# A change to a kernel

A Trainium2 kernel in Tile. Each change is traced through the code before it is run; then its result is given, and at the end why.

## The inputs

From the reference program:

~~~python
kernel_name = 'mk_macaron_d1_jaxref_r8_ae60fc'
_drawn_inputs = setup_inputs
def setup_inputs(seed: int=0):
    np.random.seed(seed)
    _w = jnp.asarray
    def _L0_attn_setup():
        import jax, jax.numpy as jnp
        import numpy as np
        DIM = 128
        DIM_HEAD = 16
        HEADS = 8
        EPS = 1e-05
        def rms_norm(x, gamma):
            n = jnp.sqrt(jnp.sum(x * x, axis=-1, keepdims=True))
            return gamma * (x / jnp.maximum(n, 1e-12)) * x.shape[-1] ** 0.5
        def second_taylor_expansion(x):
            d = x.shape[-1]
            x0 = jnp.ones(x.shape[:-1] + (1,), dtype=x.dtype)
            x2 = jnp.einsum('...i,...j->...ij', x, x) * 0.5 ** 0.5
            x2 = x2.reshape(x.shape[:-1] + (d * d,))
            return jnp.concatenate([x0, x, x2], axis=-1)
        key = jax.random.key(seed)
        ks = jax.random.split(key, 4)
        b, n = (4, 1024)
        dim_inner = DIM_HEAD * HEADS
        x = jax.random.normal(ks[0], (b, n, DIM), dtype=jnp.float32)
        gamma = jnp.ones((DIM,), dtype=jnp.float32)
        w_q = jax.random.normal(ks[1], (DIM, dim_inner), dtype=jnp.float32) * DIM ** (-0.5)
        w_kv = jax.random.normal(ks[2], (DIM, dim_inner * 2), dtype=jnp.float32) * DIM ** (-0.5)
        w_out = jax.random.normal(ks[3], (dim_inner, DIM), dtype=jnp.float32) * dim_inner ** (-0.5)
        return {'x': x, 'gamma': gamma, 'w_q': w_q, 'w_kv': w_kv, 'w_out': w_out}
    _L0_attn_in = _L0_attn_setup()
    def _L0_ffn_setup():
        import jax, jax.numpy as jnp
        import numpy as np
        D, H, O, E, TOPK = (128, 512, 128, 8, 2)
        B, L = (2, 256)
        ROUTE_SCALE = 1.0
        key = jax.random.key(seed)
        ks = jax.random.split(key, 7)
        gb = float(np.sqrt(6.0 / (E + D)))
        return {'x': jax.random.normal(ks[0], (B, L, D), dtype=jnp.float32), 'gate_w': jax.random.uniform(ks[1], (E, D), jnp.float32, -gb, gb), 'gate_b': jnp.zeros((E,), jnp.float32), 'w1': jax.random.normal(ks[2], (E, D, H), jnp.float32) * 0.02, 'b1': jnp.zeros((E, H), jnp.float32), 'w2': jax.random.normal(ks[3], (E, H, O), jnp.float32) * 0.02, 'b2': jnp.zeros((E, O), jnp.float32)}
    _L0_ffn_in = _L0_ffn_setup()
    _d = {'L0_attn_x': _L0_attn_in['x'], 'L0_attn_gamma': _L0_attn_in['gamma'], 'L0_attn_w_q': _L0_attn_in['w_q'], 'L0_attn_w_kv': _L0_attn_in['w_kv'], 'L0_attn_w_out': _L0_attn_in['w_out'], 'L0_ffn_gate_w': _L0_ffn_in['gate_w'], 'L0_ffn_gate_b': _L0_ffn_in['gate_b'], 'L0_ffn_w1': _L0_ffn_in['w1'], 'L0_ffn_b1': _L0_ffn_in['b1'], 'L0_ffn_w2': _L0_ffn_in['w2'], 'L0_ffn_b2': _L0_ffn_in['b2']}
    _x0 = _d['L0_attn_x']
    _d['L0_attn_x'] = jax.random.normal(jax.random.fold_in(jax.random.key(seed), 1), (8, 512, 128), dtype=_x0.dtype)
    del _x0
    return _d
def setup_inputs(seed=0):
    import zlib
    import numpy as np
    out = dict(_drawn_inputs(seed))
    spreads = {'L0_attn_gamma': (1.0, 0.2),
     'L0_ffn_gate_b': (0.0, 0.8),
     'L0_ffn_b1': (0.0, 0.49),
     'L0_ffn_b2': (0.0, 0.1)}
    factors = {}
    for name, (base, spread) in spreads.items():
        noise = np.random.default_rng([zlib.crc32(name.encode()), seed]).standard_normal(out[name].shape)
        drawn = base * np.exp(spread * noise) if base else spread * noise
        out[name] = jnp.asarray(drawn.astype(out[name].dtype))
    for name, factor in factors.items():
        out[name] = (out[name] * factor).astype(out[name].dtype)
    return out
~~~

## The kernel

This version passes the check below. Parts that the changes do not touch are left out, as marked.

~~~python
from contextlib import ExitStack
from itertools import chain
import concourse.bass as bass
import concourse.tile as tile
from concourse import mybir
from concourse.masks import make_identity
from concourse._compat import with_exitstack
F32 = mybir.dt.float32
I32 = mybir.dt.int32
AF = mybir.ActivationFunctionType
ALU = mybir.AluOpType
AX = mybir.AxisListType
PSUM = bass.MemoryType.PSUM
P = 128
HEADS = 8
DH = 16
SLOT = 32
NS = 4
E = 8
LN_EPS = 1e-5
NORM_MIN = 1e-12
# ... lines 22 to 28 stand in the diff
    nc = tc.nc
    B, S, D = x.shape
# ... lines 31 to 37 stand in the diff
    prep = ctx.enter_context(tc.tile_pool(name="prep", bufs=2))
    work = ctx.enter_context(tc.tile_pool(name="work", bufs=2))
    small = ctx.enter_context(tc.tile_pool(name="small", bufs=3))
    ps_big = ctx.enter_context(tc.tile_pool(name="ps_big", bufs=2, space=PSUM))
    ps_acc = ctx.enter_context(tc.tile_pool(name="ps_acc", bufs=2, space=PSUM))
    ps_mis = ctx.enter_context(tc.tile_pool(name="ps_mis", bufs=2, space=PSUM))
    def psum_misc(name):
        return ps_mis.tile([P, S], F32, tag="mis", name=name)
    def row(t, b):
        return t[b].rearrange("(p t) d -> p t d", t=T)
    x_all = const.tile([P, B * T, D], F32, name="x_all")
    xs = [x_all[:, bass.ts(b, T), :] for b in range(B)]
    gwT = const.tile([P, E], F32, name="gwT")
    gb = const.tile([P, 1, E], F32, name="gb")
    b1s = const.tile([P, E, NC], F32, name="b1s")
    b2rows = const.tile([Q, D], F32, name="b2rows")
    gam = const.tile([P, 1], F32, name="gam")
    wq_raw = const.tile([P, HEADS * DH], F32, name="wq_raw")
    wkv_raw = const.tile([P, 2 * HEADS * DH], F32, name="wkv_raw")
    wo = const.tile([P, D], F32, name="wo")
    nc.sync.dma_start(xs[0], row(x, 0))
# ... lines 59 to 62 left out
    nc.scalar.dma_start(b2rows[0 : E * NC : NC, :], b2)
    for b in range(1, B):
        nc.sync.dma_start(xs[b], row(x, b))
# ... lines 66 to 71 left out
    all_ones = const.tile([P, P], F32, name="all_ones")
    nc.gpsimd.memset(all_ones, 1.0)
    below = const.tile([P, P], F32, name="below")
    nc.gpsimd.affine_select(out=below, in_=all_ones, compare_op=ALU.is_gt, fill=0.0, base=0, pattern=[[1, P]], channel_multiplier=-1)
    region = const.tile([P, 1, E], F32, name="region")
    for e in range(E):
        nc.gpsimd.memset(region[:, :, e : e + 1], float(e * CAP))
    iota_n = const.tile([P, NT], F32, name="iota_n")
    iota_i = const.tile([P, NT], I32, name="iota_i")
    nc.gpsimd.iota(iota_i, pattern=[[1, NT]], base=0, channel_multiplier=0)
    nc.vector.tensor_copy(iota_n, iota_i)
    before = const.tile([Q, Q], F32, name="before")
    qi = const.tile([Q, 3], I32, name="qi")
    qf = const.tile([Q, 3], F32, name="qf")
    nc.gpsimd.iota(qi[:, 0:1], pattern=[[0, 1]], base=0, channel_multiplier=1)
    nc.vector.tensor_scalar(qi[:, 1:2], qi[:, 0:1], NC.bit_length() - 1, None, ALU.arith_shift_right)
    nc.vector.tensor_scalar(qi[:, 2:3], qi[:, 0:1], NC - 1, None, ALU.bitwise_and)
# ... lines 89 to 91 left out
    qe = const.tile([Q, Q], I32, name="qe")
    nc.gpsimd.iota(qe, pattern=[[1, Q]], base=0, channel_multiplier=0)
    nc.vector.tensor_scalar(qe, qe, NC.bit_length() - 1, None, ALU.arith_shift_right)
    nc.vector.tensor_copy(before, qe)
    nc.vector.tensor_scalar(before, before, qf[:, 1:2], lead, ALU.is_gt, ALU.mult)
    chunk_of = const.tile([Q, NC, NT], F32, name="chunk_of")
    for c in range(NC):
        nc.vector.tensor_scalar(chunk_of[:, c, :], iota_n[0:Q], 0.0, float(c), ALU.mult, ALU.add)
    nc.vector.tensor_scalar(chunk_of, chunk_of, qf[:, 2:3], None, ALU.is_equal)
    last = const.tile([Q, 1], F32, name="last")
    nc.vector.tensor_scalar(last, qf[:, 1:2], float(E), None, ALU.is_equal)
    spare = const.tile([Q, 1], F32, name="spare")
    nc.vector.tensor_scalar(spare, last, 4.0 * NT, None, ALU.mult)
    which = const.tile([Q, 3], F32, name="which")
    nc.vector.tensor_scalar(which[:, 0:1], qf[:, 1:2], lead, None, ALU.mult)
    nc.vector.scalar_tensor_tensor(which[:, 0:1], last, -float(E), which[:, 0:1], ALU.mult, ALU.add)
    nc.vector.tensor_scalar(which[:, 1:2], qf[:, 1:2], float(CAP), None, ALU.mult)
    nc.vector.tensor_copy(which[:, 2:3], lead)
    steps = const.tile([1, 2 * NT], F32, name="steps")
    nc.vector.memset(steps, 0.0)
    nc.vector.tensor_scalar(steps[:, NT : 2 * NT], iota_n[0:1], float(N), None, ALU.mult)
    b1T32 = const.tile([Q, P], F32, name="b1T32")
    def last_on(engine):
        return next(i for i in reversed(nc.cur_bb.bb.instructions) if i.engine == engine)
    def apart(key, i):
# ... lines 117 to 124 stand in the diff
    yrows = [const.tile([P, 2, B * T], I32, name=f"yrows{i}") for i in range(2)]
    gates = [const.tile([P, 2, B * T], F32, name=f"gates{i}") for i in range(2)]
    runs = {}
    for n in (1, 2):
# ... lines 129 to 140 stand in the diff
        out=count4, in_=count4, compare_op=ALU.not_equal, fill=float(S), base=-DH, pattern=[[-SLOT, NS]], channel_multiplier=1
    )
    count = const.tile([P, 1], F32, name="count")
    nc.vector.tensor_reduce(count, count4, AX.X, ALU.add)
    order = const.tile([P, 1, E], F32, name="order")
    for e in range(E):
        nc.gpsimd.memset(order[:, :, e : e + 1], float(E - e))
    ones = const.tile([P, 1], F32, name="ones")
    nc.gpsimd.memset(ones, 1.0)
    vs = [const.tile([P, T, HEADS, SLOT], F32, name=f"v{i}") for i in range(3)]
    for v in vs:
        nc.gpsimd.memset(v, 0.0)
        nc.gpsimd.memset(v[:, :, :, DH : DH + 1], 1.0)
    gam_k = const.tile([P, 1], F32, name="gam_k")
    gam_q = const.tile([P, 1], F32, name="gam_q")
    wq = const.tile([P, 2, NS, 2, DH], F32, name="wq")
    wk = const.tile([P, HEADS * DH], F32, name="wk")
# ... lines 158 to 161 left out
    def attention_weights():
        nc.vector.tensor_scalar(gam_k, gam, float(D) ** 0.5, None, ALU.mult)
        nc.vector.tensor_scalar(gam_q, gam_k, float(DH) ** -0.5, None, ALU.mult)
# ... lines 165 to 167 left out
        for k in range(2):
            nc.vector.tensor_scalar(wq[:, k, :, k, :], raw_q[:, :, k, :], gam_q, None, ALU.mult)
            nc.vector.tensor_scalar(wvs[:, k, :, 0:DH], raw_v[:, :, k, :], gam_k, None, ALU.mult)
        nc.vector.tensor_scalar(wk, wkv_raw[:, 0:nk], gam_k, None, ALU.mult)
        nc.vector.tensor_scalar(wv, wkv_raw[:, nk : 2 * nk], gam_k, None, ALU.mult)
    pb1 = psum_misc("pb1")
    nc.tensor.transpose(pb1[0 : E * NC, 0:P], b1s.rearrange("p e c -> p (e c)"), ident)
    nc.vector.memset(b1T32, 0.0)
    nc.vector.tensor_copy(b1T32[0 : E * NC, :], pb1[0 : E * NC, 0:P])
    def rsqrt(v, C, name):
        half = small.tile([P, C], I32, tag="rs_half", name=f"rh_{name}")
        nc.vector.tensor_scalar(half, v.bitcast(I32), 1, None, ALU.logical_shift_right)
        seed = small.tile([P, C], I32, tag="rs_seed", name=f"rs_{name}")
        nc.vector.tensor_scalar(seed, half, -1.0, RSQRT_SEED, ALU.mult, ALU.add)
        y = seed.bitcast(F32)
        for i in range(3):
            t = small.tile([P, C], F32, tag="rs_t", name=f"rt_{name}_{i}")
            nc.vector.scalar_tensor_tensor(t, y, -0.5, y, ALU.mult, ALU.mult)
            nc.vector.tensor_tensor(t, t, v, ALU.mult)
            nxt = small.tile([P, C], F32, tag=f"rs_y{i}", name=f"ry_{name}_{i}")
            nc.vector.scalar_tensor_tensor(nxt, t, 1.5, y, ALU.add, ALU.mult)
            y = nxt
        return y
    def normed(xt, C, rms, name):
        stats = small.tile([P, C, 6], F32, tag="stats", name=f"st_{name}")
# ... lines 193 to 200 stand in the diff
        r = rsqrt(v, C, f"{name}l")
        if rms:
            n2 = small.tile([P, C], F32, tag="n2", name=f"n2_{name}")
# ... lines 204 to 218 stand in the diff
        for t in range(T):
            nc.tensor.transpose(pt[:, bass.ts(t, P)], xn[:, T * b + t, :], ident)
        xnT = prep.tile([P, S], F32, tag="xnT", name=f"xnT_{name}_{b}", bufs=3)
        nc.scalar.copy(xnT, pt)
        return xnT
    class Route:
        def __init__(self, b, n, second):
# ... lines 226 to 237 stand in the diff
                    nc.tensor.matmul(pl[:, bass.ts(i * T + t, E)], lhsT=xnT[i][:, bass.ts(t, P)], rhs=gwT, start=True, stop=True)
            def bc(a):
                return a.unsqueeze(2).to_broadcast([P, C, E])
            def new(tag, shape=(P, C, E)):
                return small.tile(list(shape), F32, tag=tag, name=f"{tag}_{name}")
            lg = new("lg")
            nc.vector.tensor_tensor(lg, pl[:, 0 : C * E].rearrange("p (t e) -> p t e", e=E), gb.to_broadcast([P, C, E]), ALU.add)
            m = new("m", (P, C))
# ... lines 246 to 251 stand in the diff
            nc.vector.tensor_reduce(sm, ex, AX.X, ALU.add)
            rs = new("rsm", (P, C))
            nc.vector.reciprocal(rs, sm)
            pr = new("pr")
            nc.vector.tensor_tensor(pr, ex, bc(rs), ALU.mult)
            chose, gate = choices[s][:, :, cols], gates[s][:, :, cols]
            def first_max(p, k):
                w = chose[:, k]
                nc.vector.tensor_reduce(gate[:, k], p, AX.X, ALU.max)
                nc.vector.tensor_tensor(w, p, bc(gate[:, k]), ALU.is_equal)
                nc.vector.tensor_tensor(w, w, order.to_broadcast([P, C, E]), ALU.mult)
                top = new(f"top{k}", (P, C))
                nc.vector.tensor_reduce(top, w, AX.X, ALU.max)
# ... lines 265 to 270 stand in the diff
            )
            two = first_max(rest, 1)
            nc.vector.tensor_scalar(gate, gate, 0.5, None, ALU.mult)
            yield
            took = new("took", (P, E, C))
            nc.vector.tensor_tensor(took.rearrange("p e t -> p t e"), one, two, ALU.add)
            upto = new("upto", (P, E, C))
            nc.vector.tensor_tensor_scan(
                upto.rearrange("p e t -> p (e t)"), runs[n], took.rearrange("p e t -> p (e t)"), 0.0, ALU.mult, ALU.add
# ... lines 280 to 290 stand in the diff
            nc.vector.tensor_tensor(both, chose, place.unsqueeze(1).to_broadcast([P, 2, C, E]), ALU.mult)
            nc.vector.tensor_reduce(at[s][:, :, cols], both, AX.X, ALU.add)
            nc.vector.tensor_copy(rows[s][:, :, cols], at[s][:, :, cols])
            yield
# ... lines 295 to 320 stand in the diff
            nt = small.tile([Q, 1], F32, tag="nt", name=f"nt_{name}")
# ... lines 322 to 327 stand in the diff
            nc.vector.tensor_tensor(hi, lo, nt, ALU.add)
            take = small.tile([Q, NT], F32, tag="take", name=f"take_{name}")
            nc.vector.tensor_scalar(take, iota_n[0:Q], lo, None, ALU.is_ge)
            nc.vector.scalar_tensor_tensor(take, iota_n[0:Q], hi, take, ALU.is_lt, ALU.mult)
            take4 = small.tile([Q, NC, NT], F32, tag="take4", name=f"take4_{name}")
            nc.vector.tensor_tensor(take4, chunk_of, take.unsqueeze(1).to_broadcast([Q, NC, NT]), ALU.mult)
            ev = small.tile([Q, 2], F32, tag="ev", name=f"ev_{name}")
# ... lines 335 to 355 stand in the diff
            nc.vector.tensor_scalar(n8, pc[:, 0:E], float(N - 1), None, ALU.add)
            nc.vector.tensor_scalar(n8, n8, N.bit_length() - 1, None, ALU.arith_shift_right)
            t8 = small.tile([P, E], F32, tag="t8", name=f"t8_{name}")
            nc.vector.tensor_copy(t8, n8)
            upto = small.tile([P, E], F32, tag="upto", name=f"upto_{name}")
            nc.vector.tensor_tensor_scan(upto, t8, t8, 0.0, ALU.add, ALU.bypass)
# ... lines 362 to 377 stand in the diff
            w1t = work.tile([P, H], F32, tag="w1t", name=f"w1t_{name}", bufs=4)
# ... lines 379 to 385 stand in the diff
        def turn(self, j):
            name = f"{self.name}_{j}"
            pt = psum_misc(f"pt_{name}")
            for u in range(N // P):
                nc.tensor.transpose(pt[:, bass.ts(u, P)], self.x[j][:, u, :], ident)
            self.xT[j] = work.tile([P, N], F32, tag="xT", name=f"xT_{name}", bufs=3)
            nc.vector.tensor_copy(self.xT[j], pt[:, 0:N])
        def first(self, j):
            name = f"{self.name}_{j}"
            self.h[j] = []
            for c in range(NC):
                if c == 0:
                    ph = ps_big.tile([P, NC, N], F32, tag="big", name=f"ph_{name}")
                nc.tensor.matmul(ph[:, c], lhsT=self.w[j][0][:, bass.ts(c, P)], rhs=self.xT[j], start=True, stop=True)
                h = work.tile([P, N], F32, tag="h", name=f"h_{name}_{c}", bufs=10)
                bias = self.bias[:, c, j : j + 1]
                if c % 2 == 0:
                    nc.scalar.activation(h, ph[:, c], AF.Relu, bias=bias)
                else:
                    nc.vector.tensor_scalar(h, ph[:, c], bias, 0.0, ALU.add, ALU.max)
                self.h[j].append(h)
        def second(self, j):
            name = f"{self.name}_{j}"
            py = ps_acc.tile([P, N], F32, tag="acc", name=f"py_{name}")
            for c in range(NC):
                nc.tensor.matmul(py, lhsT=self.w[j][1][:, c, :], rhs=self.h[j][c], start=(c == 0), stop=(c == NC - 1))
            self.yT[j] = work.tile([P, N], F32, tag="yT", name=f"yT_{name}", bufs=3)
            nc.scalar.activation(self.yT[j], py, AF.Identity, bias=self.bias[:, NC, j : j + 1])
        def back(self, j):
            name = f"{self.name}_{j}"
            pb = psum_misc(f"py_{name}")
            for u in range(N // P):
# ... lines 418 to 437 stand in the diff
        def prep(self):
            name = self.name
            xnT = transposed(self.xn, self.at, name)
            yield
            self.q = []
            for k in range(3):
                w = wk if k == 2 else wq[:, k].rearrange("p s k d -> p (s k d)")
                pq = psum_misc(f"pq_{name}_{k}")
                nc.tensor.matmul(pq, lhsT=w, rhs=xnT, start=True, stop=True)
                t = prep.tile([P, S], F32, tag=f"q{k}", name=f"q{k}_{name}")
                nc.scalar.copy(t, pq)
                self.q.append(t)
                if k == 1:
                    yield
            yield
            self.v = vs[self.b % 3]
            pv = psum_misc(f"pv_{name}")
            for t in range(T):
                nc.tensor.matmul(pv[:, bass.ts(t, P)], lhsT=xnT[:, bass.ts(t, P)], rhs=wv, start=True, stop=True)
            nc.vector.tensor_copy(
                self.v.rearrange("p t h s -> p (t h) s")[:, :, 0:DH], pv.rearrange("p (n d) -> p n d", d=DH)
            )
            xsum = small.tile([P, 1], F32, tag="xsum", name=f"xsum_{name}")
            nc.vector.tensor_reduce(xsum, xnT, AX.X, ALU.add)
            pc = psum_misc(f"pc_{name}")
            for k in range(2):
                nc.tensor.matmul(pc[:, k : k + 1], lhsT=wvs[:, k].rearrange("p s d -> p (s d)"), rhs=xsum, start=True, stop=True)
            self.sums = small.tile([P, 2], F32, tag="sums", name=f"sums_{name}")
            nc.vector.tensor_scalar(self.sums, pc[:, 0:2], count, None, ALU.add)
            self.late, self.av = [], {}
            self.o = work.tile([P, T, HEADS, DH], F32, tag="on", name=f"on_{name}")
            yield
        def step(self, i):
            k, t = divmod(i, T)
            name = f"{self.name}_{i}"
            pss = []
            for j in range(NS):
                if j % 2 == 0:
                    ps = ps_big.tile([P, 2, S], F32, tag="big", name=f"ps_{name}_{j}")
                    pss.append(ps)
                rows = bass.ts(j, SLOT)
                nc.tensor.matmul(ps[:, j % 2], lhsT=self.q[2][rows, bass.ts(t, P)], rhs=self.q[k][rows, :], start=True, stop=True)
            ws = []
            for j in range(2):
                w = work.tile([P, 2, S], F32, tag="w", name=f"w_{name}_{j}", bufs=6)
                if j == 1 and t == T - 1:
                    s1 = work.tile([P, 2, S], F32, tag="s1", name=f"s1_{name}")
                    nc.vector.tensor_scalar(s1, pss[j], 1.0, None, ALU.add)
                    nc.vector.tensor_tensor(w, s1, s1, ALU.mult)
                else:
                    nc.scalar.activation(w, pss[j], AF.Square, bias=ones)
                ws.append(w)
            if t == 0:
                self.av[k] = ps_acc.tile([P, S], F32, tag="acc", name=f"pav_{name}")
            self.run_late()
            def values():
                for j in range(NS):
                    nc.tensor.matmul(
                        self.av[k][bass.ts(j, SLOT), :], lhsT=self.v[:, t, 2 * j + k, :], rhs=ws[j // 2][:, j % 2], start=(t == 0), stop=(t == T - 1)
# ... lines 497 to 499 left out
            self.late.append(values)
        def run_late(self):
            self.late = [n for f in self.late if (n := f())]
        def divided(self, k):
            name = f"{self.name}_{k}"
            o = work.tile([P, S], F32, tag="o", name=f"o_{name}")
            nc.scalar.activation(o, self.av[k], AF.Identity, bias=self.sums[:, k : k + 1])
            pd = psum_misc(f"pd_{name}")
            for t in range(T):
                nc.tensor.transpose(pd[:, bass.ts(t, P)], o[:, bass.ts(t, P)], ident)
            pd = pd.rearrange("p (t s d) -> p t s d", t=T, s=NS)
            d = small.tile([P, T, NS], F32, tag="d", name=f"d_{name}")
            nc.vector.tensor_scalar(d, pd[:, :, :, DH], 2.0 * DEN_MIN, None, ALU.max)
            nc.vector.reciprocal(d, d)
            nc.vector.tensor_tensor(
                self.o.rearrange("p t (s k) d -> p t s k d", k=2)[:, :, :, k, :],
                pd[:, :, :, 0:DH],
                d.unsqueeze(3).to_broadcast([P, T, NS, DH]),
                ALU.mult,
            )
        def tail(self):
            self.run_late()
            yield
            self.run_late()
            yield
            pt = psum_misc(f"po_t_{self.name}")
            for t in range(T):
                nc.tensor.transpose(pt[:, bass.ts(t, P)], self.o[:, t].rearrange("p h d -> p (h d)"), ident)
            oT = work.tile([P, S], F32, tag="oT", name=f"oT_{self.name}")
            nc.scalar.copy(oT, pt)
            yield
            po = psum_misc(f"po_{self.name}")
            for t in range(T):
                nc.tensor.matmul(po[:, bass.ts(t, P)], lhsT=oT[:, bass.ts(t, P)], rhs=wo, start=True, stop=True)
            xt = xs[self.b].rearrange("p t d -> p (t d)")
            nc.vector.tensor_tensor(xt, po, xt, ALU.add)
            yield
    def gathered(b, s):
        y = work.tile([P, T, 2, D], F32, tag="yk", name=f"yk_{s}_{b}", bufs=3)
# ... lines 539 to 545 stand in the diff
        for t in range(T):
            for k in range(2):
                xt = xs[b][:, t, :]
# ... lines 549 to 597 stand in the diff
    L0_attn_w_q,
    L0_attn_w_kv,
    L0_attn_w_out,
    L0_ffn_gate_w,
    L0_ffn_gate_b,
    L0_ffn_w1,
    L0_ffn_b1,
    L0_ffn_w2,
    L0_ffn_b2,
):
    import numpy as np
    import concourse.bacc as bacc
    from concourse.bass_utils import run_bass_kernel_spmd
    b1 = np.asarray(L0_ffn_b1)
    ins = {
        "x": L0_attn_x,
        "gamma": L0_attn_gamma,
# ... lines 615 to 626 left out
    for name, a in ins.items():
        a = np.ascontiguousarray(a)
        arrays[f"in_{name}_dram"] = a
        args.append(nc.dram_tensor(f"in_{name}_dram", a.shape, mybir.dt.from_np(a.dtype), kind="ExternalInput").ap())
    args.append(nc.dram_tensor("out_0_dram", arrays["in_x_dram"].shape, F32, kind="ExternalOutput").ap())
# ... lines 632 to 635 left out
~~~

## The check

Each version is built for the chip and then run in the instruction-level simulator with its race detector on. The run must end, and the outputs must be finite and agree with the reference within bounds. A version can fail by a data race, a semaphore race, a deadlock, NaN or inf, wrong values, a read of memory that it has not written, or a refusal by the build. The simulator fills memory that was never written with NaN and refuses most reads of bytes that still belong to an earlier tile. Tile gives a tile its slot at its first write; tiles of one tag take their slots in the order in which the code first writes them, while other ready work may be reordered; a deadlock over slots is found when the kernel is built.

## Change 1, to the kernel above

~~~diff
--- before.py
+++ after.py
@@ -22,7 +22,7 @@
 DEN_MIN = 1e-5
 RSQRT_SEED = float(0x5F3759DF)
 N = 256
-CAP = 4096 + N
+GROUPS = 2
 STEPS = 8
 @with_exitstack
 def macaron_kernel(ctx: ExitStack, tc: tile.TileContext, x, gamma, w_q, w_kv, w_out, gate_wT, gate_b, w1, b1T, w2, b2, out):
@@ -31,7 +31,10 @@
     H = w1.shape[2]
     T = S // P
     NC = H // P
-    NT = (2 * B * S + E * (N - 1)) // N
+    GB = B // GROUPS
+    GT = GB * T
+    NT = (2 * GB * S + E * (N - 1)) // N
+    CAP = GB * S + N
     Q = E * NC + 1
     ROWS = E * CAP + N
     const = ctx.enter_context(tc.tile_pool(name="const", bufs=1))
@@ -117,8 +120,8 @@
         tc.declare_no_dep(i.ins, group=key, reason="rows of their own")
         tc.add_to_no_dep_group(key, i.ins)
     dram = ctx.enter_context(tc.tile_pool(name="dram", bufs=1, space=bass.MemoryType.DRAM))
-    xg = [dram.tile([ROWS, D], F32, name=f"xg{i}") for i in range(2)]
-    yg = [dram.tile([NT * N, D], F32, name=f"yg{i}") for i in range(2)]
+    xg = [[dram.tile([ROWS, D], F32, name=f"xg{i}_{g}") for g in range(GROUPS)] for i in range(2)]
+    yg = [[dram.tile([NT * N, D], F32, name=f"yg{i}_{g}") for g in range(GROUPS)] for i in range(2)]
     choices = [const.tile([P, 2, B * T, E], F32, name=f"choices{i}") for i in range(2)]
     at = [const.tile([P, 2, B * T], F32, name=f"at{i}") for i in range(2)]
     rows = [const.tile([P, 2, B * T], I32, name=f"rows{i}") for i in range(2)]
@@ -129,12 +132,13 @@
         runs[n] = const.tile([P, E * n * T], F32, name=f"runs{n}")
         nc.gpsimd.memset(runs[n], 1.0)
         nc.gpsimd.memset(runs[n][:, 0 : E * n * T : n * T], 0.0)
-    counts = [[const.tile([P, E], F32, name=f"counts{i}_{b}") for b in range(B + 1)] for i in range(2)]
+    counts = [[[const.tile([P, E], F32, name=f"counts{i}_{g}_{b}") for b in range(GB + 1)] for g in range(GROUPS)] for i in range(2)]
     nil = const.tile([P, N // P, D], F32, name="nil")
     nc.gpsimd.memset(nil, 0.0)
     for i in range(2):
-        nc.gpsimd.memset(counts[i][0], 0.0)
-        apart(f"scatter{i}", nc.scalar.dma_start(xg[i][E * CAP : E * CAP + N].rearrange("(p u) d -> p u d", p=P), nil))
+        for g in range(GROUPS):
+            nc.gpsimd.memset(counts[i][g][0], 0.0)
+            apart(f"scatter{i}_{g}", nc.scalar.dma_start(xg[i][g][E * CAP : E * CAP + N].rearrange("(p u) d -> p u d", p=P), nil))
     count4 = const.tile([P, NS], F32, name="count4")
     nc.gpsimd.memset(count4, 0.0)
     nc.gpsimd.affine_select(
@@ -193,8 +197,9 @@
         mv = small.tile([P, C, 2], F32, tag="mv", name=f"mv_{name}")
         for t in range(C):
             nc.vector.bn_stats(stats[:, t, :], xt[:, t, :])
-        for t in range(C):
             nc.vector.bn_aggr(mv[:, t, :], stats[:, t, :])
+            if t % T == T - 1:
+                yield
         mean, var = mv[:, :, 0], mv[:, :, 1]
         v = small.tile([P, C], F32, tag="veps", name=f"ve_{name}")
         nc.vector.tensor_scalar(v, var, LN_EPS, None, ALU.add)
@@ -204,15 +209,19 @@
             nc.vector.scalar_tensor_tensor(n2, r, float(D), r, ALU.mult, ALU.mult)
             nc.vector.tensor_tensor(n2, n2, var, ALU.mult)
             nc.vector.tensor_scalar(n2, n2, NORM_MIN * NORM_MIN, None, ALU.max)
+            yield
             rn = rsqrt(n2, C, f"{name}r")
             both = small.tile([P, C], F32, tag="both", name=f"rb_{name}")
             nc.vector.tensor_tensor(both, r, rn, ALU.mult)
             r = both
         off = small.tile([P, C], F32, tag="off", name=f"off_{name}")
         nc.vector.scalar_tensor_tensor(off, mean, -1.0, r, ALU.mult, ALU.mult)
+        yield
         xn = prep.tile([P, C, D], F32, tag=f"xn{C}" if rms else "xr", name=f"xn_{name}", bufs=2 if rms else 4)
         for t in range(C):
             nc.scalar.activation(xn[:, t, :], xt[:, t, :], AF.Identity, bias=off[:, t : t + 1], scale=r[:, t : t + 1])
+            if t % 2 == 1:
+                yield
         return xn
     def transposed(xn, b, name):
         pt = psum_misc(f"pt_{name}_{b}")
@@ -226,12 +235,15 @@
             self.b, self.n, self.s, self.name = b, n, int(second), f"f{int(second)}_{b}"
         def prep(self):
             name, b, n, s = self.name, self.b, self.n, self.s
+            g, c = divmod(b, GB)
+            count = counts[s][g]
             C = n * T
             cols = slice(b * T, b * T + C)
-            xn = normed(x_all[:, cols, :], C, False, name)
-            yield
-            xnT = [transposed(xn, i, name) for i in range(n)]
-            yield
+            xn = yield from normed(x_all[:, cols, :], C, False, name)
+            xnT = []
+            for i in range(n):
+                xnT.append(transposed(xn, i, name))
+                yield
             pl = psum_misc(f"pl_{name}")
             for i in range(n):
                 for t in range(T):
@@ -246,6 +258,7 @@
             nc.vector.tensor_reduce(m, lg, AX.X, ALU.max)
             nc.vector.tensor_tensor(lg, lg, bc(m), ALU.subtract)
             ex = new("ex")
+            yield
             nc.scalar.activation(ex, lg, AF.Exp)
             yield
             sm = new("sm", (P, C))
@@ -265,6 +278,7 @@
                 nc.vector.tensor_tensor(w, w, bc(top), ALU.is_equal)
                 return w
             one = first_max(pr, 0)
+            yield
             rest = new("rest")
             nc.vector.scalar_tensor_tensor(
                 rest.rearrange("p t e -> p (t e)"), one.rearrange("p t e -> p (t e)"), -2.0, pr.rearrange("p t e -> p (t e)"), ALU.mult, ALU.add
@@ -280,11 +294,13 @@
             )
             prior = new("prior", (P, E, C))
             nc.vector.tensor_tensor(prior, upto, took, ALU.subtract)
-            nc.vector.tensor_tensor(counts[s][b + n], counts[s][b], upto[:, :, C - 1], ALU.add)
+            nc.vector.tensor_tensor(count[c + n], count[c], upto[:, :, C - 1], ALU.add)
+            yield
             pp = psum_misc(f"pp_{name}")[:, 0 : C * E]
             nc.tensor.matmul(pp, lhsT=below, rhs=took.rearrange("p e t -> p (e t)"), start=True, stop=False)
             nc.tensor.matmul(pp, lhsT=all_ones, rhs=prior.rearrange("p e t -> p (e t)"), start=False, stop=False)
-            nc.tensor.matmul(pp, lhsT=all_ones, rhs=counts[s][b].unsqueeze(2).to_broadcast([P, E, C]), start=False, stop=True)
+            nc.tensor.matmul(pp, lhsT=all_ones, rhs=count[c].unsqueeze(2).to_broadcast([P, E, C]), start=False, stop=True)
+            yield
             place = new("place")
             nc.vector.tensor_tensor(place, pp.rearrange("p (e t) -> p t e", e=E), region.to_broadcast([P, C, E]), ALU.add)
             both = new("sel", (P, 2, C, E))
@@ -295,26 +311,29 @@
             for t in range(C):
                 for k in range(2):
                     i = nc.gpsimd.indirect_dma_start(
-                        xg[s], bass.IndirectOffsetOnAxis(rows[s][:, k, b * T + t : b * T + t + 1], 0), xn[:, t, :], None
+                        xg[s][g], bass.IndirectOffsetOnAxis(rows[s][:, k, b * T + t : b * T + t + 1], 0), xn[:, t, :], None
                     )
-                    apart(f"scatter{s}", i)
-                if t % T == T - 1:
+                    apart(f"scatter{s}_{g}", i)
+                if t % 2 == 1:
                     yield
     class Tiles:
-        def __init__(self, second):
-            self.s = int(second)
-            self.name = f"t{self.s}"
+        def __init__(self, second, g):
+            self.s, self.g = int(second), g
+            self.name = f"t{self.s}_{g}"
+            self.x, self.w, self.xT, self.h, self.yT = {}, {}, {}, {}, {}
         def plan(self):
-            s, name = self.s, self.name
+            s, g, name = self.s, self.g, self.name
+            count = counts[s][g][GB]
             crep = small.tile([P, Q], F32, tag="crep", name=f"crep_{name}")
             nc.vector.memset(crep, 0.0)
             nc.vector.tensor_copy(
-                crep[:, 0 : E * NC].rearrange("p (e c) -> p e c", c=NC), counts[s][B].unsqueeze(2).to_broadcast([P, E, NC])
+                crep[:, 0 : E * NC].rearrange("p (e c) -> p e c", c=NC), count.unsqueeze(2).to_broadcast([P, E, NC])
             )
             pc = psum_misc(f"pc_{name}")
-            nc.tensor.matmul(pc[:, 0:E], lhsT=all_ones, rhs=counts[s][B], start=True, stop=True)
+            nc.tensor.matmul(pc[:, 0:E], lhsT=all_ones, rhs=count, start=True, stop=True)
             pn = psum_misc(f"pn_{name}")
             nc.tensor.matmul(pn[0:Q, 0:1], lhsT=crep, rhs=ones, start=True, stop=True)
+            yield
             ni = small.tile([Q, 1], I32, tag="ni", name=f"ni_{name}")
             nc.vector.tensor_scalar(ni, pn[0:Q, 0:1], float(N - 1), None, ALU.add)
             nc.vector.tensor_scalar(ni, ni, N.bit_length() - 1, None, ALU.arith_shift_right)
@@ -322,6 +341,7 @@
             nc.vector.tensor_tensor(nt, ni, spare, ALU.add)
             px = psum_misc(f"px_{name}")
             nc.tensor.matmul(px[0:Q, 0:1], lhsT=before, rhs=nt, start=True, stop=True)
+            yield
             lo = small.tile([Q, 1], F32, tag="lo", name=f"lo_{name}")
             nc.vector.tensor_copy(lo, px[0:Q, 0:1])
             hi = small.tile([Q, 1], F32, tag="hi", name=f"hi_{name}")
@@ -335,21 +355,25 @@
             nc.vector.tensor_copy(ev[:, 0:1], which[:, 0:1])
             nc.vector.scalar_tensor_tensor(ev[:, 1:2], lo, -float(N), which[:, 1:2], ALU.mult, ALU.add)
             nc.vector.tensor_tensor(ev[:, 1:2], ev[:, 1:2], which[:, 2:3], ALU.mult)
+            yield
             pe = psum_misc(f"pe_{name}")
             nc.tensor.matmul(pe[0:1, 0:NT], lhsT=ev[:, 0:1], rhs=take, start=True, stop=True)
             nc.tensor.matmul(pe[0:1, NT : 2 * NT], lhsT=ev[:, 1:2], rhs=take, start=True, stop=True)
+            yield
             self.regs = prep.tile([1, 2 * NT], I32, tag="regs", name=f"regs_{name}")
             nc.vector.tensor_tensor(self.regs, pe[0:1, 0 : 2 * NT], steps, ALU.add)
             nc.vector.tensor_scalar(self.regs[:, NT:], self.regs[:, NT:], float(E * CAP), None, ALU.min)
             ends = prep.tile([1, E], I32, tag="ends", name=f"ends_{name}")
             nc.vector.tensor_tensor(ends, pc[0:1, 0:E], region[0:1, 0, :], ALU.add)
             for e in range(E):
-                r = nc.scalar.value_load(ends[0:1, e : e + 1], min_val=0, max_val=ROWS - N)
-                i = nc.scalar.dma_start(xg[s][bass.ds(r, N)].rearrange("(p u) d -> p u d", p=P), nil)
-                apart(f"scatter{s}", i)
+                r = nc.sync.value_load(ends[0:1, e : e + 1], min_val=0, max_val=ROWS - N)
+                i = nc.sync.dma_start(xg[s][g][bass.ds(r, N)].rearrange("(p u) d -> p u d", p=P), nil)
+                apart(f"scatter{s}_{g}", i)
+            yield
             pb = psum_misc(f"pb_{name}")
             nc.tensor.matmul(pb[:, 0 : NC * NT], lhsT=b1T32, rhs=take4.rearrange("q c n -> q (c n)"), start=True, stop=True)
             nc.tensor.matmul(pb[:, NC * NT : (NC + 1) * NT], lhsT=b2rows, rhs=take, start=True, stop=True)
+            yield
             self.bias = prep.tile([P, NC + 1, NT], F32, tag="bias", name=f"bias_{name}")
             nc.vector.tensor_copy(self.bias, pb[:, 0 : (NC + 1) * NT].rearrange("p (c n) -> p c n", n=NT))
             n8 = small.tile([P, E], I32, tag="n8", name=f"n8_{name}")
@@ -362,16 +386,16 @@
             nc.vector.tensor_tensor(upto, upto, t8, ALU.subtract)
             shift = small.tile([P, E], F32, tag="shift", name=f"shift_{name}")
             nc.vector.scalar_tensor_tensor(shift, upto, float(N), region[:, 0, :], ALU.mult, ALU.subtract)
-            moved = work.tile([P, B * 2 * T, E], F32, tag="moved", name=f"moved_{name}", bufs=1)
+            yield
+            cols = slice(g * GT, (g + 1) * GT)
+            moved = work.tile([P, 2, GT, E], F32, tag="moved", name=f"moved_{name}", bufs=1)
             nc.vector.tensor_tensor(
-                moved, choices[s].rearrange("p k t e -> p (k t) e"), shift.unsqueeze(1).to_broadcast([P, B * 2 * T, E]), ALU.mult
+                moved, choices[s][:, :, cols], shift.unsqueeze(1).unsqueeze(1).to_broadcast([P, 2, GT, E]), ALU.mult
             )
-            by = small.tile([P, B * 2 * T], F32, tag="by", name=f"by_{name}")
+            by = small.tile([P, 2, GT], F32, tag="by", name=f"by_{name}")
             nc.vector.tensor_reduce(by, moved, AX.X, ALU.add)
-            nc.vector.tensor_tensor(
-                yrows[s].rearrange("p k t -> p (k t)"), by, at[s].rearrange("p k t -> p (k t)"), ALU.add
-            )
-            self.x, self.w, self.xT, self.h, self.yT = {}, {}, {}, {}, {}
+            nc.vector.tensor_tensor(yrows[s][:, :, cols], by, at[s][:, :, cols], ALU.add)
+            yield
         def load(self, j):
             name = f"{self.name}_{j}"
             e = nc.sync.value_load(self.regs[0:1, j : j + 1], min_val=0, max_val=E - 1)
@@ -379,7 +403,7 @@
             nc.sync.dma_start(w1t, w1[bass.ds(e, 1)].rearrange("one p h -> p (one h)"))
             self.x[j] = work.tile([P, N // P, D], F32, tag="xt", name=f"xt_{name}", bufs=4)
             r = nc.sync.value_load(self.regs[0:1, NT + j : NT + j + 1], min_val=0, max_val=E * CAP)
-            nc.sync.dma_start(self.x[j], xg[self.s][bass.ds(r, N)].rearrange("(p u) d -> p u d", p=P))
+            nc.sync.dma_start(self.x[j], xg[self.s][self.g][bass.ds(r, N)].rearrange("(p u) d -> p u d", p=P))
             w2t = work.tile([P, NC, D], F32, tag="w2t", name=f"w2t_{name}", bufs=4)
             nc.sync.dma_start(w2t, w2[bass.ds(e, 1)].rearrange("one (c p) o -> p (one c) o", p=P))
             self.w[j] = w1t, w2t
@@ -418,20 +442,27 @@
                 nc.tensor.transpose(pb[:, bass.ts(u, P)], self.yT[j][:, bass.ts(u, P)], ident)
             y = work.tile([P, N // P, D], F32, tag="y", name=f"y_{name}", bufs=3)
             nc.vector.tensor_copy(y.rearrange("p u d -> p (u d)"), pb[:, 0:N])
-            nc.sync.dma_start(yg[self.s][bass.ts(j, N)].rearrange("(p u) d -> p u d", p=P), y)
-        def run(self):
-            self.plan()
-            for j in range(-3, NT + 1):
-                if j + 3 < NT:
-                    self.load(j + 3)
-                if 0 <= j + 2 < NT:
-                    self.turn(j + 2)
-                if 0 <= j + 1 < NT:
-                    self.first(j + 1)
-                if 0 <= j < NT:
-                    self.second(j)
-                if 0 <= j - 1:
-                    self.back(j - 1)
+            nc.sync.dma_start(yg[self.s][self.g][bass.ts(j, N)].rearrange("(p u) d -> p u d", p=P), y)
+    def tiles(groups, sides):
+        seq = [(t, j) for t in groups for j in range(NT)]
+        L = len(seq)
+        going = []
+        for n in range(-3, L + 1):
+            if n + 3 < L and seq[n + 3][1] == 0:
+                for s in going:
+                    yield from s
+                going = []
+            for lag, stage in ((3, "load"), (2, "turn"), (1, "first"), (0, "second"), (-1, "back")):
+                if 0 <= n + lag < L:
+                    t, j = seq[n + lag]
+                    getattr(t, stage)(j)
+            if n >= 0 and n % NT == 0 and n < L:
+                going += sides[n // NT]
+            for _ in range(2):
+                going = [s for s in going if next(s, going) is not going]
+            yield
+        for s in going:
+            yield from s
     class Attention:
         def __init__(self, b):
             self.b, self.name = b, f"a_{b}"
@@ -539,7 +570,7 @@
         for t in range(T):
             for k in range(2):
                 nc.gpsimd.indirect_dma_start(
-                    y[:, t, k], None, yg[s], bass.IndirectOffsetOnAxis(yrows[s][:, k, b * T + t : b * T + t + 1], 0)
+                    y[:, t, k], None, yg[s][b // GB], bass.IndirectOffsetOnAxis(yrows[s][:, k, b * T + t : b * T + t + 1], 0)
                 )
         return y
     def combine(b, s, y):
@@ -549,49 +580,85 @@
                 nc.vector.scalar_tensor_tensor(xt, y[:, t, k], gates[s][:, k, b * T + t : b * T + t + 1], xt, ALU.mult, ALU.add)
     def ready(group):
         ys = [gathered(u.b, 0) for u in group]
+        for _ in range(3):
+            yield
         for u, y in zip(group, ys):
-            yield
             combine(u.b, 0, y)
-        yield
+            yield
         b, n = group[0].b, len(group)
-        xn = normed(x_all[:, b * T : (b + n) * T, :], n * T, True, f"a_{b}")
+        xn = yield from normed(x_all[:, b * T : (b + n) * T, :], n * T, True, f"a_{b}")
         for i, u in enumerate(group):
             u.xn, u.at = xn, i
         yield
-    for b in range(0, B, 2):
-        for _ in Route(b, 2, False).prep():
-            pass
-    Tiles(False).run()
+    def done(b):
+        y = gathered(b, 1)
+        for _ in range(3):
+            yield
+        combine(b, 1, y)
+        nc.sync.dma_start(row(out, b), xs[b])
+        yield
+    def all_of(*parts):
+        for p in parts:
+            for _ in p:
+                pass
+    def in_turn(parts):
+        going, parts = [], list(parts)
+        while going or parts:
+            if parts:
+                going.append(parts.pop(0))
+            going = [g for g in going if next(g, going) is not going]
+            yield
     units = [Attention(b) for b in range(B)]
+    experts = [[Tiles(s, g) for g in range(GROUPS)] for s in (False, True)]
     attention_weights()
-    for part in (ready(units[0:1]), units[0].prep(), ready(units[1:2])):
-        for _ in part:
-            pass
-    routes = {1: 2, 3: 2, 5: 2, 6: 1, 7: 1}
-    ending = iter(())
+    all_of(in_turn(Route(b, 2, False).prep() for b in range(0, GB, 2)), experts[0][0].plan())
+    all_of(
+        tiles(
+            experts[0],
+            (
+                [chain(in_turn(Route(b, 2, False).prep() for b in range(GB, B, 2)), experts[0][1].plan())],
+                [chain(ready(units[0:1]), units[0].prep(), ready(units[1:2]))],
+            ),
+        )
+    )
+    routes = {1: 2, 3: 2, 5: 2}
+    ending, streams = iter(()), []
     for b, unit in enumerate(units):
-        streams = [ending]
+        if b % 2 == 0 and b + 2 < B:
+            streams.append(ready(units[b + 2 : b + 4]))
         if b + 1 < B:
             streams.append(units[b + 1].prep())
-        if b % 2 == 0 and b + 2 < B:
-            streams.append(ready(units[b + 2 : b + 4]))
         for i in range(STEPS):
             unit.step(i)
-            with tc.issue_after(last_on(mybir.EngineType.DVE)):
-                for part in streams[::-1] if i else streams[:1]:
+            next(ending, None)
+            if i >= 1:
+                for part in streams:
                     next(part, None)
-        for part in streams:
-            for _ in part:
-                pass
-        ending = unit.tail()
+        all_of(*streams)
+        streams = []
+        all_of(ending) if b in (1, 3, 5) else None
+        ending = chain(ending, unit.tail())
         if b in routes:
             ending = chain(ending, Route(b + 1 - routes[b], routes[b], True).prep())
-    for _ in ending:
-        pass
-    Tiles(True).run()
-    for b in range(B):
-        combine(b, 1, gathered(b, 1))
-        nc.sync.dma_start(row(out, b), xs[b])
+        if b == GB - 1:
+            ending = chain(ending, experts[1][0].plan())
+    all_of(
+        tiles(
+            experts[1],
+            (
+                [chain(ending, Route(B - 2, 2, True).prep(), experts[1][1].plan())],
+                [done(b) for b in range(GB)],
+            ),
+        ),
+        in_turn(done(b) for b in range(GB, B)),
+    )
+    last = {}
+    for i in list(nc.cur_bb.bb.instructions):
+        if i.engine in last:
+            tc.add_manual_dep(
+                i, last[i.engine].name, mybir.DependencyInfo(mybir.DependencyClass.NoSync, mybir.DependencyReason.DATA), reason="order of the source"
+            )
+        last[i.engine] = i
 def kernel(
     L0_attn_x,
     L0_attn_gamma,
~~~

### Trace

**Step 1. Hunks in order.**
- Constants: `CAP` leaves module level, and `GROUPS = 2` arrives. `GB`, `GT` and `CAP` are now local, and `NT` is computed from `GB`.
- DRAM: `xg` and `yg` become lists indexed `[s][g]`. `counts` becomes `[s][g][b]`, and there is a nil scatter per group.
- `normed` becomes a generator with yields. Its `bn_aggr` joins the first loop.
- `Route.prep`: more yields, `count[c]` per group, scatter to `xg[s][g]`.
- `Tiles.plan` becomes a generator with eight yields. It touches `mis` PSUM tiles `pc`, `pn`, `px`, `pe`, `pb`. The end-of-region DMAs move from scalar to sync. `moved`, `by` and `yrows` take group columns.
- `load` and `back` index by group. `run` is replaced by `tiles(groups, sides)`, which mixes side generators with tile stages.
- `gathered` reads `yg[s][b // GB]`. `ready` and the new `done` are generators, joined by `all_of` and `in_turn`.
- The driver is rewritten. `issue_after` goes, and at the end every instruction gets a NoSync edge to the previous one on its engine.

**Step 2. Sizes.** B=8, S=512, T=4, so GB=4 and GT=16. NT = (2·4·512 + 8·255)//256 = 6136//256 = 23. CAP = 2048+256 = 2304, and ROWS = 8·2304+256 = 18688. One expert can receive at most 2048 rows of a group, since the two choices of a token differ. The nil block of 256 rows therefore ends at 2304 at most, inside the region. Can the tile count exceed 23? The sum of ceilings is at most floor(6136/256) = 23. `take` covers 23 columns, and `Q` does not depend on NT. Column NC·NT+NT = 115 fits a PSUM bank of 512 fp32 values. The sizes close.

**Step 3. Shapes and names.** `choices[s][:, :, cols]` is [P,2,16,8]. `shift.unsqueeze(1).unsqueeze(1)` is [P,1,1,8], broadcast to the same shape. `by` is [P,2,16], and so are the `at` and `yrows` slices. All are VectorE operands in SBUF. `count = counts[s][g]` is a local inside `prep`, and `plan` has its own. The [P,1] constant `count` in `Attention.prep` comes from the outer scope and is not rebound there. `self.x` and the other dictionaries are now created in `__init__`. `moved` drops from 2048 to 1024 bytes per partition, and the largest SBUF tiles do not grow.

**Step 4. Counts by group.** Routes at b=0 and 2 give c=0 and 2, writing `count[2]` and `count[4]`. Routes at b=4 and 6 give g=1 with the same c. `count[0]` is memset for each g, and `plan` reads index GB=4. Later second-side routes start at b=0, 2, 4 (keys 1, 3, 5) and `Route(B - 2, 2, True)` gives b=6. Each read index has a writer earlier in the source.

**Step 5. PSUM slots of `mis`.** `ps_mis` has `bufs=2`, and all of `psum_misc` uses `tag="mis"`. Each tile is [128,512] fp32, 2 KiB, one bank. The other pools take 2·2 banks for `big` and 2 for `acc`, so all eight banks are in use. How long does `plan` hold them?
- `pc` is written first and last read by `nc.vector.tensor_scalar(n8, pc[:, 0:E], ...)`, after yield 6.
- `pn` is live across yield 1, read by `ni`.
- `px` is live across yield 2, read by `tensor_copy(lo, px[0:Q, 0:1])`.
- `pe` is live across yield 4, and `pb` across yield 6.

At yields 1, 2, 4 and 6 both slots are therefore held. In the first call, `all_of(in_turn(...), experts[0][0].plan())`, nothing comes between the yields. Each later tile there waits only for an earlier-written reader, so that call closes.

**Step 6. Does a stage land between those yields in the first `tiles` call?** L = 46, and n runs from -3 to 46. `sides[0]` enters at n=0 and is drained when `seq[n + 3][1] == 0`, that is n+3=23, n=20. It can get up to two `next` calls for each of n=0..19, 40 in all.

Yields of a two-batch `Route.prep` (C=8, rms False):
- 2 in the statistics loop, 1 after `off`, 4 in the activation loop: 7.
- 2 for the transposes: 9.
- After `ex = new("ex")`: 10. After Exp: 11. After `one`: 12. After the gate scaling: 13. After `count[c + n]`: 14. After `pp`: 15. After `rows`: 16.
- 4 in the scatter loop: 20.

In `in_turn`, route 4 yields in rounds 1..20 and route 6 in rounds 2..21. Round 22 finds route 6 exhausted and still yields. `plan` yields k=1..8 are thus calls 23..30. Iteration n issues calls 2n+1 and 2n+2, so n=11 issues 23 and 24 and stops at plan yield 2. The drain at n=20 comes too late to matter.

**Step 7. Iteration n=12, by hand.** On entry `pc` holds one `mis` slot and `px` the other. `load` of entry 15 uses no PSUM. `turn` of entry 14 runs:
`pt = psum_misc(...)`, two `nc.tensor.transpose(pt...)`, then `nc.vector.tensor_copy(self.xT[j], pt[:, 0:N])`.
The transposes are the first write of `pt`, so they need a slot. It can come only from `px`, freed after the VectorE copy into `lo`, or from `pc`, freed after `n8`, later still. Both are traced at n=12 or later, after the `xT` copy.

**Step 8. Could VectorE run the `lo` copy ahead of the `xT` copy?** A free scheduler could, since `lo` needs only the finished `px` matmul. The final loop removes that freedom: `tc.add_manual_dep(i, last[i.engine].name, ... NoSync ...)` for every instruction in the block, reason "order of the source". The `lo` copy then follows, through the chain of VectorE edges, the `xT` copy of entry 14. The cycle is:
- `pt` transpose waits for the slot of `px` (or `pc`);
- that release waits for the `lo` copy (or `n8`);
- the `lo` copy waits in VectorE order for the `xT` copy;
- the `xT` copy waits for the `pt` transpose.

No member can go first. Is the parity of the yields essential? Were the boundary on odd yields, yield 1 would hold `pc` and `pn` across a `turn` just the same.

**Step 9. Routes beside tiles.** A route holds only `pp` across yield 15. The two routes are one round apart, so one slot stays free for `turn` and `back`. `pt` in `transposed` and `pl` are read before their yields. That part closes.

**Step 10. Remaining places.** `experts[1][0].plan()` is also advanced one yield per attention step, beside `prep` streams that take `mis` tiles, so the same hazard can return there. The end-of-region nil DMAs share a no-dependency group with the scatters. Their rows start at the group's final count and lie past the real rows, so the writes are disjoint. Loads from `xg[s][g]` follow in the source and are outside that group. The unseen lines of the host wrapper are not judged.

**Step 11. Weighing.** Ranges, shapes and group indices hold. The slot cycle at n=12 is fixed by the source order and the engine chains, so it exists on every schedule and should be met while slots are assigned, before any simulation. The forecast is a deadlock over the two `mis` slots. The remaining doubt is a miscounted yield or a looser effect of the manual edges.

Verdict before the run: it deadlocks (chance of passing: 7 in 100).

### Result

The version deadlocked.

~~~text
DeadlockException: Deadlock detected!
Tile pt_t0_0_14_1846 (needed by I-1847, InstMatmult from kernel.py::414) is waiting for a slot of tag 'mis' of pool 'ps_mis' (bufs=2); all of that tag's slots are held by pc_t0_1_1811, px_t0_1_1820.
If the tiles on a line above must be live at the same time, raise bufs= for their tag or give some of them another tag.
  line 699, in kernel: with tile.TileContext(nc) as tc:
~~~

## Trying a fix

Steps 5 to 8 hold: `pt_t0_0_14` finds both `mis` slots under `pc_t0_1` and `px_t0_1`. No `plan` yield may cross a live `mis` tile. The same slip holds `acc`: unit 6's undrained `tail` and unit 7 keep both slots when `py` comes, so 7 must drain too.

~~~diff
--- before.py
+++ after.py
@@ -332,7 +332,9 @@
             pc = psum_misc(f"pc_{name}")
             nc.tensor.matmul(pc[:, 0:E], lhsT=all_ones, rhs=count, start=True, stop=True)
+            tot = small.tile([P, E], F32, tag="tot", name=f"tot_{name}")
+            nc.vector.tensor_copy(tot, pc[:, 0:E])
+            yield
             pn = psum_misc(f"pn_{name}")
             nc.tensor.matmul(pn[0:Q, 0:1], lhsT=crep, rhs=ones, start=True, stop=True)
-            yield
             ni = small.tile([Q, 1], I32, tag="ni", name=f"ni_{name}")
             nc.vector.tensor_scalar(ni, pn[0:Q, 0:1], float(N - 1), None, ALU.add)
@@ -340,7 +342,7 @@
             nt = small.tile([Q, 1], F32, tag="nt", name=f"nt_{name}")
             nc.vector.tensor_tensor(nt, ni, spare, ALU.add)
+            yield
             px = psum_misc(f"px_{name}")
             nc.tensor.matmul(px[0:Q, 0:1], lhsT=before, rhs=nt, start=True, stop=True)
-            yield
             lo = small.tile([Q, 1], F32, tag="lo", name=f"lo_{name}")
             nc.vector.tensor_copy(lo, px[0:Q, 0:1])
@@ -360,10 +362,9 @@
             nc.tensor.matmul(pe[0:1, 0:NT], lhsT=ev[:, 0:1], rhs=take, start=True, stop=True)
             nc.tensor.matmul(pe[0:1, NT : 2 * NT], lhsT=ev[:, 1:2], rhs=take, start=True, stop=True)
-            yield
             self.regs = prep.tile([1, 2 * NT], I32, tag="regs", name=f"regs_{name}")
             nc.vector.tensor_tensor(self.regs, pe[0:1, 0 : 2 * NT], steps, ALU.add)
             nc.vector.tensor_scalar(self.regs[:, NT:], self.regs[:, NT:], float(E * CAP), None, ALU.min)
             ends = prep.tile([1, E], I32, tag="ends", name=f"ends_{name}")
-            nc.vector.tensor_tensor(ends, pc[0:1, 0:E], region[0:1, 0, :], ALU.add)
+            nc.vector.tensor_tensor(ends, tot[0:1, :], region[0:1, 0, :], ALU.add)
             for e in range(E):
                 r = nc.sync.value_load(ends[0:1, e : e + 1], min_val=0, max_val=ROWS - N)
@@ -374,9 +375,8 @@
             nc.tensor.matmul(pb[:, 0 : NC * NT], lhsT=b1T32, rhs=take4.rearrange("q c n -> q (c n)"), start=True, stop=True)
             nc.tensor.matmul(pb[:, NC * NT : (NC + 1) * NT], lhsT=b2rows, rhs=take, start=True, stop=True)
-            yield
             self.bias = prep.tile([P, NC + 1, NT], F32, tag="bias", name=f"bias_{name}")
             nc.vector.tensor_copy(self.bias, pb[:, 0 : (NC + 1) * NT].rearrange("p (c n) -> p c n", n=NT))
             n8 = small.tile([P, E], I32, tag="n8", name=f"n8_{name}")
-            nc.vector.tensor_scalar(n8, pc[:, 0:E], float(N - 1), None, ALU.add)
+            nc.vector.tensor_scalar(n8, tot, float(N - 1), None, ALU.add)
             nc.vector.tensor_scalar(n8, n8, N.bit_length() - 1, None, ALU.arith_shift_right)
             t8 = small.tile([P, E], F32, tag="t8", name=f"t8_{name}")
@@ -637,5 +637,5 @@
         all_of(*streams)
         streams = []
-        all_of(ending) if b in (1, 3, 5) else None
+        all_of(ending) if b in (1, 3, 5, 7) else None
         ending = chain(ending, unit.tail())
         if b in routes:
~~~

Every `mis` tile of `plan` is now read before its next yield, and `tot` carries the counts in SBUF. Only a route's `pp` crosses a yield, leaving one slot for the stages. Draining at 7 frees unit 6's `acc` tile before the second `tiles` call. The added risks are the few bytes of `tot`, a tag of `small` or `work` short of a slot under the fixed source order, and likely contents of left-out lines. These weigh less than the closed cycles. Chance of passing: 80 in 100.

The patched version passed the check.

The run confirms that the patch cures the build's `mis` deadlock; the patched version was not run on a chip. "No `plan` yield may cross a live `mis` tile" is too strict: one held tile leaves a slot. `plan` gives up two of eight yields. Draining at b=7 gives up the overlap of the leftover route and `tail` with the second `tiles` call. The `acc` fault is counted from code: no message showed it, and no run tested that hunk alone.

## Why change 1 failed

The deciding rule comes from code and message: a bank is freed only after its last reader, and here that reader is ordered behind the tile that waits. Before the change, `run` called `plan()` as a plain function, so no stage stood between a `mis` write and its read, and the source had no loop that chained each engine's instructions.

On a chip. The build stops while the instructions are being ordered, so no program exists and nothing reaches a chip.

The trace in hindsight. The forecast was right, and Steps 6 to 8 decided it.

Step 10 is false in "`experts[1][0].plan()` is also advanced one yield per attention step". Ahead of it in `ending` stand the 4 yields of `tail` and 20 of the route. Units 4 and 5 make only 16 `next` calls, and `all_of(ending)` at b=5 then runs that plan through without interleaving.

By hand count and not run, the failing version has the `mis` hazard in `experts[1][1].plan()` too. There 16 leftover yields and 20 of the last route precede it, so its yields 1 and 2 are calls 37 and 38, at n=18. The patched version's `plan` lacks it.

The trace counts the banks of `acc` but does not follow who holds its slots. Units 6 and 7 make 16 `next` calls against 24 yields of unit 5's `tail` and the route, so unit 6's `tail` has not begun when the second `tiles` call starts. The call of `divided`, which reads the `acc` tiles, stands in left-out lines, but the last `values` of a unit for k=1 run only in its `tail`. The k=1 `acc` tiles of units 6 and 7 should therefore be unread at the first `py`, at n=0, before any side runs.

To carry over. When a generator that allocates tiles of a pool is interleaved with other work on the same tag, list the tiles still unread at each yield. If they fill `bufs`, and the pinned engine order puts the reads that would free them behind work that needs the next tile of that tag from the other stream, the build deadlocks.
